# A change to a kernel

A Trainium2 kernel in raw Bass. Each change is traced through the code before it is run; then its result is given, and at the end why.

## The inputs

From the reference program:

~~~python
kernel_name = 'mk_prb_d2_jaxref_r8_4d9aff'
~~~

The reference program's inputs, by name, type and shape:

~~~text
L0_attn_x: float32 [4, 1024, 256]
L0_attn_w_dq: float32 [256, 96]
L0_attn_g_q: float32 [96]
L0_attn_w_uq: float32 [96, 3072]
L0_attn_w_dkv: float32 [256, 64]
L0_attn_w_kr: float32 [256, 64]
L0_attn_g_kv: float32 [64]
L0_attn_w_uk: float32 [64, 2048]
L0_attn_w_uv: float32 [64, 2048]
L0_attn_w_o: float32 [2048, 256]
L0_ffn_W0: float32 [1024, 256]
L0_ffn_bias0: float32 [1024]
L0_ffn_W1: float32 [256, 1024]
L0_ffn_bias1: float32 [256]
L1_attn_W_q: float32 [256, 256]
L1_attn_W_kv: float32 [256, 256]
L1_attn_W_o: float32 [256, 256]
L1_ffn_gate_w: float32 [256, 768]
L1_ffn_up_w: float32 [256, 768]
L1_ffn_down_w: float32 [768, 256]
L1_ffn_gate_scale: float32 [768]
L1_ffn_up_scale: float32 [768]
L1_ffn_down_scale: float32 [256]
~~~

## The kernel

This version passes the check below. Parts that the changes do not touch are left out, as marked.

~~~python
from contextlib import ExitStack
import concourse.bass as bass
from concourse import mybir
F32 = mybir.dt.float32
F16 = mybir.dt.float16
BF16 = mybir.dt.bfloat16
U32 = mybir.dt.uint32
ALU = mybir.AluOpType
ACT = mybir.ActivationFunctionType
AX_X = mybir.AxisListType.X
P = 128
HALF = 512
WUP = 64.0
WO1UP = 16.0
FDOWN = 1.0 / 64
LN_EPS = 1e-5
RMS_EPS = 1e-6
def two_layer_kernel(nc, a, out):
    B, S, D = a["x"].shape
    T = S // P
    QL, KL, ROPE = 96, 64, 64
    LAT = QL + KL + ROPE
    NP = a["w_pe"].shape[1]
    H = 2 * NP
# ... lines 25 to 28 left out
    DC = D // P
    STEPS = 2 * T
    TASKS = 3 * T
    LAST = NP // 2 - 1
    with ExitStack() as ctx:
        def sb(name, shape, dt):
            return ctx.enter_context(nc.sbuf_tensor(name, shape, dt))
        def sem(name):
            return ctx.enter_context(nc.semaphore(name))
        ps = ctx.enter_context(nc.psum_tensor("ps", [P, 8, HALF], F32))
# ... lines 39 to 72 left out
        kT_h, kT_l = [kTe_h, kTo_h], [kTe_l, kTo_l]
        v_h, v_l = (sb(f"v_{x}", [P, T, KL], F16) for x in "hl")
        negmax = sb("negmax", [P, STEPS], F32)
        rowsum = sb("rowsum", [P, STEPS], F32)
# ... lines 77 to 122 left out
        QT = reg_q[:, :].bitcast(F16).rearrange("p (r e j n) -> p r e j n", r=2, e=2, j=2)
# ... lines 124 to 139 left out
        N = {}
        def per_row(name, n):
            s = sem(name)
            N[id(s)] = n
            return s
# ... lines 145 to 184 left out
        q_mm = per_row("q_mm", 6 * NP)
        q_ev = per_row("q_ev", 6 * NP)
        q_add = per_row("q_add", 4 * NP)
        q_hi = per_row("q_hi", 4 * NP)
# ... lines 189 to 194 left out
        pt_lo = per_row("pt_lo", TASKS * NP)
        pv_done = per_row("pv_done", STEPS * NP)
        rinv_done = per_row("rinv_done", STEPS // 4 * NP)
        o_done = per_row("o_done", STEPS // 4 * NP)
        ot_tr = per_row("ot_tr", 2 * T)
        ot_hi = per_row("ot_hi", 2 * T)
        ot_lo = per_row("ot_lo", 2 * T)
        op_mm = per_row("op_mm", T)
        op_add = per_row("op_add", T)
        ff_mm = per_row("ff_mm", 2 * NF0)
        ff_act = per_row("ff_act", 2 * NF0)
        fe_mm = per_row("fe_mm", T)
        fe_ev = per_row("fe_ev", T)
        fe_add = per_row("fe_add", T)
        sp_mm = per_row("sp_mm", T)
        sp_cp = per_row("sp_cp", T)
        sp_sq = per_row("sp_sq", T)
        sp_ss = per_row("sp_ss", T)
        sp_sd = per_row("sp_sd", 1)
        sp_rr = per_row("sp_rr", 1)
        sp_n = per_row("sp_n", T)
        sp_run = per_row("sp_run", T - 2)
        g_mm = per_row("g_mm", 2 * NF1)
        u_mm = per_row("u_mm", 2 * NF1)
        g_act = per_row("g_act", 2 * NF1)
        fz_done = per_row("fz_done", 2 * NF1)
        f_hi = per_row("f_hi", 2 * NF1)
        f_lo = per_row("f_lo", 2 * NF1)
        cs_mm = per_row("cs_mm", T)
        cs_m = per_row("cs_m", T)
        cs_y = per_row("cs_y", 2 * T)
        yt_tr = per_row("yt_tr", T)
        yt_hi = per_row("yt_hi", T)
        yt_lo = per_row("yt_lo", T)
        l1_mm = per_row("l1_mm", T)
        l1_ev = per_row("l1_ev", T)
        def wait(eng, s, b, n):
            eng.wait_ge(s, b * N[id(s)] + n)
        def bank(i, n=HALF):
            return ps[:, i, 0:n]
        ORDER = [T - 1 - k // 2 if k % 2 == 0 else k // 2 for k in range(T)]
        def step_of(s):
            i = ORDER[s % T]
            return s % STEPS // T, i, 1 + (i >= T // 2)
        def o_slot(i):
            return {0: 0, 1: 1, T - 2: 2, T - 1: 3}.get(i, i - 2)
        def tasks_before(s):
            return 3 * (s // 2) + 2 * (s % 2)
        def first(dp):
            return isinstance(dp, int) and dp == 0
        def last(dp):
            return isinstance(dp, int) and dp == LAST
        Q_AT = {0: 0, 1: 1, 4: 2, 5: 3, 8: 4, 9: 5}
        QH_AT = {4: 0, 7: 1, 11: 2, 13: 3}
        AHEAD = {2: ([], [("turn", 0), ("turn", 1)]), 3: ([("turn", 2), ("turn", 3)], [("latent", 0), ("latent", 1)]),
                 4: ([("latent", 2), ("latent", 3)], [("latent", 4), ("latent", 5)]),
                 5: ([("latent", 6), ("latent", 7)], [("normal", 0)]),
                 6: ([("turn_latent", 0), ("turn_latent", 1)], [("turn_latent", 2), ("turn_latent", 3)]),
                 7: ([("turn_latent", 4), ("turn_latent", 5)], [("query", 0), ("query", 1)]),
                 8: ([("query", 2), ("query", 3), ("low", 0)], [("low", 1), ("query", 4), ("query", 5)]),
                 9: ([("low", 2)], [("low", 3)])}
        TURNS = [(0, 0), (1, 0), (0, 1), (0, 2), (1, 1), (1, 2)]
        CHUNK = 768
        ROUND = 7
        def round_float8(eng, ops, done, before, w, o, m, c):
            cs = slice(c * CHUNK, (c + 1) * CHUNK)
            w, o = w[:, cs], o[:, :, :].rearrange("p k n -> p (k n)")[:, cs]
            n = before * ROUND
            ops.tensor_scalar(m, m, 2.0 ** -6, 1.5 * 2.0 ** 20, ALU.max, ALU.mult).then_inc(done, 1)
            eng.wait_ge(done, n + 1)
            ops.tensor_tensor(w, w, m, ALU.add).then_inc(done, 1)
            eng.wait_ge(done, n + 2)
            ops.tensor_tensor(w, w, m, ALU.subtract).then_inc(done, 1)
            eng.wait_ge(done, n + 3)
            ops.tensor_tensor(m, w, w, ALU.mult).then_inc(done, 1)
            eng.wait_ge(done, n + 4)
            ops.tensor_scalar(m, m, 448.0 ** 2, 3e38, ALU.is_gt, ALU.mult).then_inc(done, 1)
            eng.wait_ge(done, n + 5)
            ops.tensor_scalar(m, m, 3e38, 0.0, ALU.mult, ALU.mult).then_inc(done, 1)
            eng.wait_ge(done, n + 6)
            ops.tensor_tensor(o, w, m, ALU.add).then_inc(done, 1)
            eng.wait_ge(done, n + 7)
        block = ctx.enter_context(nc.Block())
        @block.sync
        def _(sp):
            def load(done, *pairs):
                for dst, src in pairs:
                    sp.dma_start(dst, src).then_inc(done, 16)
            def flat_k(w, k):
                return w.rearrange("p (k n) -> p k n", k=k)
            def by_rows(w):
                return w.rearrange("(k p) n -> p k n", p=P)
            load(in_gate, (flat_k(s_gate, DC), by_rows(a["gate_w"])))
            load(in_small, (ident[:, :], a["consts"][0]), (s_mask, a["consts"][3]), (s_lat, a["w_lat"]),
                 (gq[:, :], a["g_q"]), (gkv[0:KL, :], a["g_kv"]), (gkv[KL:P, :], a["g_kv"]))
            sp.wait_ge(w_const, 1)
            load(in_small, (ge[0:KL, :], a["g_kv"]), (go[KL:P, :], a["g_kv"]))
            load(x_in, (xn, a["x"][0].rearrange("(t p) n -> p t n", p=P)))
            load(in_query, (s_uqT, a["w_uqT"]), (s_ukT, a["w_ukT"]),
                 (s_wq[:, :, 0, 64:128], a["w_pe"][:, :, 0, :]), (s_wq[:, :, 1, 0:64], a["w_pe"][:, :, 1, :]),
                 (s_wq[:, :, 2, 0:128], a["w_pe"][:, :, 2:4, :].rearrange("p r j n -> p r (j n)")))
            load(in_up, (flat_k(s_up, DC), by_rows(a["up_w"])))
            load(in_rot, (cos_t[:, :, :], a["cs"][0]), (sin_t[:, :, :], a["cs"][1]),
                 (st[:, :], a["rot"][2]), (ct_e[:, :], a["rot"][0]), (ct_o[:, :], a["rot"][1]))
            sp.wait_ge(w_mm, 1)
            load(in_down, (flat_k(s_down, NF1), by_rows(a["down_w"])))
# ... lines 301 to 309 left out
            def store(b):
                for t in range(T):
                    sp.wait_ge(row_free, b * T + t + 2)
                    sp.dma_start(out[b, t * P:(t + 1) * P, :], outb[:, t % 2, :]).then_inc(stored[t % 2], 16)
                for s in stored:
                    sp.wait_ge(s, b * (16 * T // 2) + 16 * T // 2)
# ... lines 316 to 322 left out
        def _(pe):
            def product3(o, l_h, l_l, r_h, r_l, start=True, stop=True):
                nc.tensor.matmul(o, l_h, r_h, start=start, stop=False)
                nc.tensor.matmul(o, l_h, r_l, start=False, stop=False)
                return nc.tensor.matmul(o, l_l, r_h, start=False, stop=stop)
            def fold_queries():
                pe.wait_ge(in_query, 16 * 5)
                for h in range(H):
                    mm = nc.tensor.matmul(ps[0:QL, h // 8, h % 8 * 64:h % 8 * 64 + 64], s_uqT[:, h, :], s_ukT[:, h, :],
                                          start=True, stop=True)
                mm.then_inc(w_mm, 1)
# ... lines 334 to 346 left out
            def fold_outputs(g, where):
                for r in range(2):
                    for e in range(2):
                        h = 4 * g + 2 * r + e
                        mm = nc.tensor.matmul(ps[64 * e:64 * e + 64, where, r * D:(r + 1) * D], s_uvT[:, h, :],
                                              s_wo[:, h, :], start=True, stop=True)
                mm.then_inc(w_mm, 1)
            def turn(b, L, g):
                wait(pe, L["xn"], b, 2 * g + 2)
                if g >= 2:
                    wait(pe, L["lo"], b, g - 1)
                for k in range(DC):
                    for j in range(2):
                        tr = nc.tensor.transpose(ps[:, 2 + g % 2, 256 * k + P * j:256 * k + P * j + P],
                                                 xn[:, 2 * g + j, k * P:(k + 1) * P], ident[:, :])
                tr.then_inc(L["tr"], 1)
            def latent(b, t):
                wait(pe, ln[0]["lo"], b, 4 if t < 2 else t // 2 + 1)
                if t >= 2:
                    wait(pe, lat_ev, b, t - 1)
                for k in range(DC):
                    tt = slice(t * P, (t + 1) * P)
                    mm = product3(bank(2 + t % 2, LAT), xT_h[:, k, tt], xT_l[:, k, tt], wlat_h[:, k, :],
                                  wlat_l[:, k, :], start=(k == 0), stop=(k == DC - 1))
                mm.then_inc(lat_mm, 1)
            def turn_latent(b, n):
                half, what = TURNS[n]
                if n == 0:
                    wait(pe, kq_n, b, 1)
                if n == 2:
                    wait(pe, k_rot, b, 1)
                if n >= 2:
                    wait(pe, kq_lo, b, n - 1)
                src, lo, w = ((qn, 0, QL), (kcat, 0, P), (kcat, 64, P))[what]
                for i in range(4):
                    tr = nc.tensor.transpose(ps[0:w, 2 + n % 2, P * i:P * i + P],
                                             src[:, 4 * half + i, lo:lo + w], ident[:, :])
                tr.then_inc(kq_tr, 1)
            def query(b, pair, j, where):
                half, r = 1 - j // 3, (2, 0, 1)[j % 3]
                hs = slice(HALF * half, HALF * half + HALF)
                product3(bank(where), wq_h[:, pair, r, :], wq_l[:, pair, r, :], qT_h[:, hs], qT_l[:, hs]).then_inc(q_mm, 1)
            def scores(b, dp, s):
                head, i, banks = step_of(s)
                r = s // STEPS
                if s % STEPS in (0, 1, T):
                    wait(pe, q_lo, b, 8 * dp + 4 * r + {0: 1, 1: 3, T: 4}[s % STEPS])
                if not (first(dp) and s < 2):
                    wait(pe, exp_done, b, dp * 2 * STEPS + s - 1)
                l_h, l_l = (QT[:, r, head, x, i * P:(i + 1) * P] for x in range(2))
                for c in range(banks):
                    w = min((i + 1) * P - c * HALF, HALF)
                    o = ps[:, 2 * (s % 2) + c, 0:w]
                    k_h, k_l = kT_h[head][:, c * HALF:c * HALF + w], kT_l[head][:, c * HALF:c * HALF + w]
                    mm = product3(o, l_h, l_l, k_h, k_l, stop=(c < banks - 1))
                    if c == banks - 1:
                        mm = nc.tensor.matmul(o[:, w - P:w], identb[:, :], maskb[:, :], start=False, stop=True)
                mm.then_inc(qk_done, 1)
            def turn_probs(b, dp, s):
                head, i, banks = step_of(s)
                wait(pe, exp_done, b, dp * 2 * STEPS + s + 1)
                for c in range(banks):
                    n = tasks_before(s) + c
                    if not (first(dp) and n < 3):
                        wait(pe, pt_lo, b, dp * 2 * TASKS + n - 2)
                    for j in range(4 * c, min(4 * c + 4, i + 1)):
                        tr = nc.tensor.transpose(ps[:, 3 + n % 3, (j - 4 * c) * P:(j - 4 * c + 1) * P],
                                                 prob[:, s % 4, j * P:(j + 1) * P], ident[:, :])
                    tr.then_inc(pt_ready, 1)
            def values(b, dp, s):
                head, i, banks = step_of(s)
                wait(pe, pt_lo, b, dp * 2 * TASKS + tasks_before(s + 1))
                if s % 4 == 0 and not (first(dp) and s == 0):
                    wait(pe, o_done, b, dp * 2 * (STEPS // 4) + s // 4)
                slot = o_slot(i)
                o = ps[:, 6, slot * KL:(slot + 1) * KL]
                for j in range(i + 1):
                    mm = product3(o, pT_h[:, s % 2, j * P:(j + 1) * P], pT_l[:, s % 2, j * P:(j + 1) * P],
                                  v_h[:, j, :], v_l[:, j, :], start=(j == 0), stop=(j == i))
                mm.then_inc(pv_done, 1)
            def double_pair(b, dp):
                for s in range(2 * STEPS):
                    scores(b, dp, s)
                    if not (first(dp) and s < 3):
                        turn_probs(b, dp, s - 3)
                    j = Q_AT.get(s % STEPS)
                    r = s // STEPS
                    if j is not None and not (last(dp) and r == 1):
                        wait(pe, q_ev, b, dp * 12 + 6 * r + 6 + j)
                        query(b, 2 * dp + r + 1, j, 7)
                    if not (first(dp) and s < 4):
                        values(b, dp, s - 4)
            def turn_out(b, t):
                for c in range(2):
                    if t >= 2:
                        wait(pe, ot_lo, b, 2 * (t - 2) + c + 1)
                    for j in range(4):
                        tr = nc.tensor.transpose(ps[:, 2 * (t % 2) + c, j * P:(j + 1) * P],
                                                 o_sb[:, t, (4 * c + j) * P:(4 * c + j + 1) * P], ident[:, :])
                    tr.then_inc(ot_tr, 1)
            def project(b, t):
                wait(pe, ot_lo, b, 2 * t + 2)
                if t >= 2:
                    wait(pe, op_add, b, t - 1)
                for r in range(NP):
                    rs_ = slice(r * P, (r + 1) * P)
                    mm = product3(bank(6 + t % 2, D), pT_h[:, t % 2, rs_], pT_l[:, t % 2, rs_], wb_h[:, r, :],
                                  wb_l[:, r, :], start=(r == 0), stop=(r == NP - 1))
                mm.then_inc(op_mm, 1)
            def hidden(b, n):
                half, f = n // NF0, n % NF0
                if n >= 2:
                    wait(pe, ff_act, b, n - 1)
                for k in range(DC):
                    for w in (w0_h, w0_l):
                        mm = nc.tensor.matmul(bank(4 + n % 2), w[:, k, f * P:(f + 1) * P],
                                              xT_h[:, k, half * HALF:(half + 1) * HALF],
                                              start=(k == 0 and w is w0_h), stop=(k == DC - 1 and w is w0_l))
                mm.then_inc(ff_mm, 1)
            def feed_out(b, t):
                wait(pe, ff_act, b, NF0 * (t // 4 + 1))
                if t < 2:
                    wait(pe, ot_lo, b, 2 * T)
                else:
                    wait(pe, fe_ev, b, t - 1)
                for f in range(NF0):
                    for w in (w1_h, w1_l):
                        mm = nc.tensor.matmul(bank(t % 2, D), dT[:, f, t * P:(t + 1) * P], w[:, f, :],
                                              start=(f == 0 and w is w1_h), stop=(f == NF0 - 1 and w is w1_l))
                mm.then_inc(fe_mm, 1)
            def spectra(b, t):
                wait(pe, ln[1]["lo"], b, t // 2 + 1)
                if t >= 2:
                    wait(pe, sp_sq, b, t - 1)
                for k in range(DC):
                    tt = slice(t * P, (t + 1) * P)
                    mm = product3(bank(4 + t % 2), xT_h[:, k, tt], xT_l[:, k, tt], wsp_h[:, k, :], wsp_l[:, k, :],
                                  start=(k == 0), stop=(k == DC - 1))
                mm.then_inc(sp_mm, 1)
            def gate_up(b, n):
                half, f = n // NF1, n % NF1
                if n >= 2:
                    wait(pe, g_act, b, n - 1)
                    wait(pe, fz_done, b, n - 1)
                for w, at, done in ((gate_w, 0, g_mm), (up_w, 2, u_mm)):
                    for k in range(DC):
                        for x in (xT_h, xT_l):
                            mm = nc.tensor.matmul(bank(at + n % 2), w[:, k, f * P:(f + 1) * P],
                                                  x[:, k, half * HALF:(half + 1) * HALF],
                                                  start=(k == 0 and x is xT_h), stop=(k == DC - 1 and x is xT_l))
                    mm.then_inc(done, 1)
            def cumulate(b, t):
                wait(pe, sp_n, b, t + 1)
                if t >= 2:
                    wait(pe, sp_run, b, t - 1)
                    wait(pe, cs_m, b, t - 1)
                mm = nc.tensor.matmul(bank(4 + t % 2, D), tri[:, :], spec[:, t, D:2 * D], start=True, stop=(t == 0))
                if t:
                    before = spec[:, 0, D:2 * D] if t == 1 else run[:, t, :]
                    mm = nc.tensor.matmul(bank(4 + t % 2, D), ones[:, :], before, start=False, stop=True)
                mm.then_inc(cs_mm, 1)
            def turn_prod(b, t):
                wait(pe, cs_y, b, 2 * t + 2)
                if t >= 2:
                    wait(pe, yt_lo, b, t - 1)
                for k in range(DC):
                    tr = nc.tensor.transpose(ps[:, 6 + t % 2, k * P:(k + 1) * P], prod[:, t % 2, k * P:(k + 1) * P],
                                             ident[:, :])
                tr.then_inc(yt_tr, 1)
            def outputs(b, t):
# ... lines 517 to 520 left out
                for k in range(DC):
                    product3(bank(t % 2, D), sT_h[:, t % 2, k, :], sT_l[:, t % 2, k, :], wo1_h[:, k, :], wo1_l[:, k, :],
                             start=(k == 0), stop=(k == DC - 1))
                for f in range(NF1):
                    for x in (fT_h, fT_l):
                        mm = nc.tensor.matmul(ps[:, t % 2, D:2 * D], x[:, f, t * P:(t + 1) * P], down_w[:, f, :],
                                              start=(f == 0 and x is fT_h), stop=(f == NF1 - 1 and x is fT_l))
                mm.then_inc(l1_mm, 1)
            def first_query(b, j):
                wait(pe, kq_lo, b, min(j + 5, 6))
                if j >= 2:
                    wait(pe, q_ev, b, j - 1)
                query(b, 0, j, 2 + j % 2)
            def ahead(b, items):
                for kind, n in items:
                    if kind == "turn":
                        turn(b, ln[0], n)
                    elif kind == "latent":
                        latent(b, n)
                    elif kind == "turn_latent":
                        turn_latent(b, n)
                    elif kind == "query":
                        first_query(b, n)
            def row(b, following):
                double_pair(b, 0)
                with pe.Fori(1, LAST) as dp:
                    double_pair(b, dp)
                double_pair(b, LAST)
                for s in range(2 * STEPS, 2 * STEPS + 4):
                    if s < 2 * STEPS + 3:
                        turn_probs(b, LAST, s - 3)
                    values(b, LAST, s - 4)
                wait(pe, o_done, b, NP * STEPS // 4)
                turn_out(b, 0)
                for t in range(T):
# ... lines 556 to 566 left out
                for t in range(T):
                    spectra(b, t)
                    if t == 2 or t == 3:
                        turn(b, ln[1], t)
                pe.wait_ge(w_qp, 3 * ROUND)
# ... lines 572 to 589 left out
                if following:
                    wait(pe, l1_ev, b, T)
                    wait(pe, v_lo, b + 1, 1)
                    wait(pe, q_ev, b + 1, 6)
            pe.wait_ge(in_small, 16 * 8)
            fold_queries()
# ... lines 596 to 612 left out
            wait(pe, v_lo, 0, 1)
            wait(pe, q_ev, 0, 6)
            with pe.Fori(0, B - 1) as b:
                row(b, True)
            row(B - 1, False)
        @block.scalar
        def _(act):
            def copy(o, i, **kw):
                return nc.scalar.activation(o, i, ACT.Copy, **kw)
            def fold_queries():
                act.wait_ge(in_query, 16 * 5)
                act.wait_ge(w_mm, 1)
                for e in range(2):
                    src = ps[0:QL, 0:2, :].rearrange("p c (r e n) -> p (c r) e n", e=2, n=64)[:, :, e, :]
                    copy(s_wq[:, :, e, 64 * e:64 * e + 64], src).then_inc(w_cp, 1)
                act.wait_ge(w_cp, 2)
                act.wait_ge(w_const, 3)
                copy(wq_h[:, :, :, :], s_wq, scale=gq[:, 0:1]).then_inc(w_hi, 1)
            def roots(b, L, half):
                wait(act, L["mv"], b, 4 * half + 4)
                hs = slice(4 * half, 4 * half + 4)
                nc.scalar.activation(sd[:, hs], mv[:, hs, 1], ACT.Sqrt, bias=eps[:, 0:1]).then_inc(L["sd"], 1)
            def normalise(b, half):
                wait(act, ln0_shift, b, half + 1)
                for t in range(4 * half, 4 * half + 4):
                    nc.scalar.activation(xn[:, t, :], xn[:, t, :], ACT.Identity, bias=shift[:, t:t + 1],
                                         scale=rstd[:, t:t + 1]).then_inc(ln[0]["xn"], 1)
            def turned(b, L, g):
                wait(act, L["tr"], b, g + 1)
                copy(xT_h[:, :, 256 * g:256 * g + 256], ps[:, 2 + g % 2, :].rearrange("p (k n) -> p k n", k=DC)).then_inc(L["hi"], 1)
            def latent(b, t):
                wait(act, lat_mm, b, t + 1)
                src = bank(2 + t % 2)
                nc.scalar.activation(qn[:, t, :], src[:, 0:QL], ACT.Square, accum_out=ss[:, 0, t:t + 1])
                nc.scalar.activation(kcat[:, t, 0:KL], src[:, QL:QL + KL], ACT.Square, accum_out=ss[:, 1, t:t + 1])
                copy(lat[:, t, :], src[:, 0:LAT]).then_inc(lat_ev, 1)
                if t == T - 1:
                    wait(act, lat_ev, b, T)
                    nc.scalar.activation(rs[:, 0, :], ss[:, 0, :], ACT.Sqrt, bias=eps[:, 1:2], scale=1.0 / QL)
                    nc.scalar.activation(rs[:, 1, :], ss[:, 1, :], ACT.Sqrt, bias=eps[:, 1:2], scale=1.0 / KL).then_inc(lat_sd, 1)
            def turn_latent(b, n):
                if n == 0:
                    wait(act, kq_n, b, 1)
                    copy(v_h[:, :, :], kcat[:, :, 0:KL]).then_inc(v_hi, 1)
                wait(act, kq_tr, b, n + 1)
                half, what = TURNS[n]
                hs = slice(HALF * half, HALF * half + HALF)
                if what == 0:
                    copy(qT_h[:, hs], ps[0:QL, 2 + n % 2, :]).then_inc(kq_hi, 1)
                elif what == 1:
                    copy(kTe_h[:, hs], bank(2 + n % 2), scale=ge[:, 0:1]).then_inc(kq_hi, 1)
                else:
                    copy(kTo_h[:, hs], bank(2 + n % 2), scale=go[:, 0:1]).then_inc(kq_hi, 1)
            def query_hi(b, before, r, i):
                half, e = 1 - i // 2, i % 2
                wait(act, q_add, b, before + i + 1)
                copy(QT[:, r, e, 0, half * HALF:(half + 1) * HALF], qt[1 + e][:, half, :]).then_inc(q_hi, 1)
            def exponent(b, dp, s):
                head, i, banks = step_of(s)
                wait(act, max_done, b, dp * 2 * STEPS + s + 1)
                if not (first(dp) and s < 4):
                    wait(act, pt_ready, b, dp * 2 * TASKS + tasks_before(s - 3))
                if s % 4 == 0 and not (first(dp) and s < STEPS):
                    wait(act, o_done, b, dp * 2 * (STEPS // 4) + s // 4 - STEPS // 4 + 1)
                w = (i + 1) * P
                sum_slot = s % STEPS // 4 * 4 + o_slot(i)
                nc.scalar.activation(prob[:, s % 4, 0:w], ps[:, 2 * (s % 2):2 * (s % 2) + banks, :].rearrange("p c n -> p (c n)")[:, 0:w],
                                     ACT.Exp, bias=negmax[:, s % STEPS:s % STEPS + 1],
                                     accum_out=rowsum[:, sum_slot:sum_slot + 1]).then_inc(exp_done, 1)
            def probs_hi(b, dp, s):
                head, i, banks = step_of(s)
                if not (first(dp) and s < 2):
                    wait(act, pv_done, b, dp * 2 * STEPS + s - 1)
                for c in range(banks):
                    n = tasks_before(s) + c
                    w = min((i + 1) * P - c * HALF, HALF)
                    wait(act, pt_ready, b, dp * 2 * TASKS + n + 1)
                    copy(pT_h[:, s % 2, c * HALF:c * HALF + w], bank(3 + n % 3, w)).then_inc(pt_hi, 1)
            def double_pair(b, dp):
                for s in range(2 * STEPS):
                    if not (first(dp) and s < 1):
                        exponent(b, dp, s - 1)
                    if not (first(dp) and s < 3):
                        probs_hi(b, dp, s - 3)
                    i, r = QH_AT.get(s % STEPS), s // STEPS
                    if i is not None and not (last(dp) and r == 1):
                        query_hi(b, dp * 8 + 4 * r + 4, 1 - r, i)
            def out_hi(b, t):
                for c in range(2):
                    if t >= 2 and c == 0:
                        wait(act, op_mm, b, t - 1)
                    wait(act, ot_tr, b, 2 * t + c + 1)
                    copy(pT_h[:, t % 2, c * HALF:(c + 1) * HALF], bank(2 * (t % 2) + c)).then_inc(ot_hi, 1)
            def gelu(b, n):
                half, f = n // NF0, n % NF0
                wait(act, ff_mm, b, n + 1)
                nc.scalar.activation(dT[:, f, half * HALF:(half + 1) * HALF], bank(4 + n % 2), ACT.Gelu,
                                     bias=bias0[:, f:f + 1], scale=1 / WUP).then_inc(ff_act, 1)
            def ahead(b, items):
                for kind, n in items:
                    if kind == "turn":
                        turned(b, ln[0], n)
                    elif kind == "latent":
                        latent(b, n)
                    elif kind == "turn_latent":
                        turn_latent(b, n)
                    elif kind == "low":
                        query_hi(b, 0, 0, n)
            def turned_prod(b, t):
                wait(act, yt_tr, b, t)
                if t >= 3:
                    wait(act, l1_mm, b, t - 2)
                copy(sT_h[:, (t - 1) % 2, :, :],
                     ps[:, 6 + (t - 1) % 2, 0:D].rearrange("p (k n) -> p k n", k=DC)).then_inc(yt_hi, 1)
            def row(b, following):
                double_pair(b, 0)
                with act.Fori(1, LAST) as dp:
                    double_pair(b, dp)
                double_pair(b, LAST)
                exponent(b, LAST, 2 * STEPS - 1)
                probs_hi(b, LAST, 2 * STEPS - 3)
                probs_hi(b, LAST, 2 * STEPS - 2)
                probs_hi(b, LAST, 2 * STEPS - 1)
                wait(act, pv_done, b, NP * STEPS)
                out_hi(b, 0)
# ... lines 738 to 745 left out
                for t in range(T):
                    if t == 1:
                        roots(b, ln[1], 1)
                    if t == 3 or t == 4:
                        turned(b, ln[1], t - 1)
                    wait(act, sp_mm, b, t + 1)
                    copy(spec[:, t, :], bank(4 + t % 2)).then_inc(sp_cp, 1)
                    if t >= 2:
                        wait(act, sp_ss, b, t - 1)
                    nc.scalar.activation(sq[:, t % 2, :], bank(4 + t % 2), ACT.Square).then_inc(sp_sq, 1)
                wait(act, sp_ss, b, T)
                nc.scalar.activation(rs2[:, :, :], ss2[:, :, :], ACT.Sqrt).then_inc(sp_sd, 1)
                for n in range(2 * NF1 + 1):
                    if n < 2 * NF1:
                        f = n % NF1
                        wait(act, g_mm, b, n + 1)
                        if n >= 2:
                            wait(act, fz_done, b, n - 1)
                        nc.scalar.activation(sil[:, n % 2, :], bank(n % 2), ACT.Silu, scale=gate_s[:, f:f + 1]).then_inc(g_act, 1)
                    if n:
                        half, f = (n - 1) // NF1, (n - 1) % NF1
# ... lines 767 to 813 left out
        def _(dve):
# ... lines 815 to 824 left out
            def split_weights(before, *parts):
                for n, (o, src, scale, h) in enumerate(parts):
                    dve.wait_ge(w_hi, before + n + 1)
                    stt(out=o, in0=src, scalar=scale, in1=h, op0=ALU.mult, op1=ALU.subtract).then_inc(w_lo, 1)
            def stats(b, L, t):
                src = xn if L is ln[0] else xb
                nc.vector.bn_stats(bnst[:, t, :], src[:, t, :]).then_inc(L["stat"], 1)
            def means(b, L, t):
                wait(dve, L["stat"], b, t + 1)
                nc.vector.memset(tick[:, t:t + 1], 0.0)
                nc.vector.bn_aggr(mv[:, t, :], bnst[:, t, :]).then_inc(L["mv"], 1)
            def normalise(b, L, half):
                wait(dve, L["sd"], b, half + 1)
                hs = slice(4 * half, 4 * half + 4)
                nc.vector.reciprocal(rstd[:, hs], sd[:, hs]).then_inc(L["rstd"], 1)
                wait(dve, L["rstd"], b, half + 1)
                if L is ln[0]:
                    stt(out=shift[:, hs], in0=mv[:, hs, 0], scalar=-1.0, in1=rstd[:, hs], op0=ALU.mult,
                        op1=ALU.mult).then_inc(ln0_shift, 1)
                    return
                for t in range(4 * half, 4 * half + 4):
                    ts(xn[:, t, :], xb[:, t, :], mv[:, t, 0:1], rstd[:, t:t + 1], ALU.subtract, ALU.mult).then_inc(L["xn"], 1)
            def turned_lo(b, L, g):
                wait(dve, L["hi"], b, g + 1)
                gs_ = slice(256 * g, 256 * g + 256)
                tt(xT_l[:, :, gs_], ps[:, 2 + g % 2, :].rearrange("p (k n) -> p k n", k=DC), xT_h[:, :, gs_],
                   ALU.subtract).then_inc(L["lo"], 1)
            def normal_latents(b):
                wait(dve, lat_sd, b, 1)
                nc.vector.reciprocal(rr[:, :, :], rs[:, :, :]).then_inc(lat_rr, 1)
                wait(dve, lat_rr, b, 1)
                tt(qn, lat[:, :, 0:QL], rr[:, 0, :].unsqueeze(2).broadcast_to([P, T, QL]), ALU.mult)
                kv_r = rr[:, 1, :].unsqueeze(2).broadcast_to([P, T, KL])
                tt(kcat[:, :, 0:KL], lat[:, :, QL:QL + KL], kv_r, ALU.mult).then_inc(kq_n, 1)
            def turn_latent(b, j):
                if j == 0:
                    wait(dve, v_hi, b, 1)
                    tt(v_l[:, :, :], kcat[:, :, 0:KL], v_h[:, :, :], ALU.subtract).then_inc(v_lo, 1)
                wait(dve, kq_hi, b, j + 1)
                half, what = TURNS[j]
                hs = slice(HALF * half, HALF * half + HALF)
                if what == 0:
                    tt(qT_l[:, hs], ps[0:QL, 2 + j % 2, :], qT_h[:, hs], ALU.subtract).then_inc(kq_lo, 1)
                else:
                    g, h_, l_ = ((ge, kTe_h, kTe_l), (go, kTo_h, kTo_l))[what - 1]
                    stt(out=l_[:, hs], in0=bank(2 + j % 2), scalar=g[:, 0:1], in1=h_[:, hs], op0=ALU.mult,
                        op1=ALU.subtract).then_inc(kq_lo, 1)
            def query_ev(b, before, j, where, lo_before=None):
                half = 1 - j // 3
                wait(dve, q_mm, b, before + j + 1)
                if j % 3 == 0 and lo_before is not None:
                    wait(dve, q_lo, b, lo_before + 2 * (j // 3) + 2)
                table = (st, ct_e, ct_o)[j % 3]
                tt(qt[j % 3][:, half, :], bank(where), table[:, half * HALF:(half + 1) * HALF], ALU.mult).then_inc(q_ev, 1)
            def first_query(b, j):
                query_ev(b, 0, j, 2 + j % 2)
                half, e = 1 - j // 3, j % 3 - 1
                if e >= 0:
                    wait(dve, q_ev, b, j + 1)
                    rows = slice(64, 128) if e == 0 else slice(0, 64)
                    tt(qt[1 + e][rows, half, :], qt[1 + e][rows, half, :], qt[0][rows, half, :], ALU.add).then_inc(q_add, 1)
            def first_low(b, i):
                half, e = 1 - i // 2, i % 2
                wait(dve, q_hi, b, i + 1)
                hs = slice(half * HALF, (half + 1) * HALF)
                tt(QT[:, 0, e, 1, hs], qt[1 + e][:, half, :], QT[:, 0, e, 0, hs], ALU.subtract).then_inc(q_lo, 1)
            def maxima(b, dp, s):
                head, i, banks = step_of(s)
                wait(dve, qk_done, b, dp * 2 * STEPS + s + 1)
                w = (i + 1) * P
                nc.vector.tensor_reduce(negmax[:, s % STEPS:s % STEPS + 1],
                                        ps[:, 2 * (s % 2):2 * (s % 2) + banks, :].rearrange("p c n -> p (c n)")[:, 0:w],
                                        AX_X, ALU.max, negate=True).then_inc(max_done, 1)
            def probs_lo(b, dp, s):
                head, i, banks = step_of(s)
                for c in range(banks):
                    n = tasks_before(s) + c
                    w = min((i + 1) * P - c * HALF, HALF)
                    wait(dve, pt_hi, b, dp * 2 * TASKS + n + 1)
                    cs = slice(c * HALF, c * HALF + w)
                    tt(pT_l[:, s % 2, cs], bank(3 + n % 3, w), pT_h[:, s % 2, cs], ALU.subtract).then_inc(pt_lo, 1)
            def sums(b, dp, s):
                wait(dve, exp_done, b, dp * 2 * STEPS + s + 1)
                nc.vector.reciprocal(rinv[:, s // 4 % 2, :], rowsum[:, s % STEPS - 3:s % STEPS + 1]).then_inc(rinv_done, 1)
            def out_ev(b, dp, s):
                head, i, banks = step_of(s)
                r = s // STEPS
                wait(dve, rinv_done, b, dp * 2 * (STEPS // 4) + s // 4 + 1)
                wait(dve, pv_done, b, dp * 2 * STEPS + s + 1)
                col = (2 * dp + r) * P + KL * head
                near = slice(1, 3) if 2 <= i < T - 2 else slice(0, 4, 3)
                tt(o_sb.rearrange("p (g v) n -> p g v n", v=2)[:, near, :, bass.ds(col, KL)],
                   bank(6, 4 * KL).rearrange("p (g v n) -> p g v n", g=2, v=2),
                   rinv[:, s // 4 % 2, :].rearrange("p (g v) -> p g v", v=2).unsqueeze(3).broadcast_to([P, 2, 2, KL]),
                   ALU.mult).then_inc(o_done, 1)
            def double_pair(b, dp):
                for s in range(2 * STEPS):
                    maxima(b, dp, s)
                    if s % 4 == 3 and not (first(dp) and s < 4):
                        out_ev(b, dp, s - 4)
                    if first(dp) and s == 3:
                        dve.wait_ge(row_free, b * T + 1)
                    if not (first(dp) and s < 3):
                        probs_lo(b, dp, s - 3)
                    if s % 4 == 2 and not (first(dp) and s < 6):
                        sums(b, dp, s - 3)
                    j, r = Q_AT.get(s % STEPS), s // STEPS
                    if j is not None and not (last(dp) and r == 1):
                        query_ev(b, dp * 12 + 6 * r + 6, j, 7, dp * 8 + 4 * r)
            def out_lo(b, t):
                for c in range(2):
                    wait(dve, ot_hi, b, 2 * t + c + 1)
                    cs = slice(c * HALF, (c + 1) * HALF)
                    tt(pT_l[:, t % 2, cs], bank(2 * (t % 2) + c), pT_h[:, t % 2, cs], ALU.subtract).then_inc(ot_lo, 1)
            def multiply(b, t):
                wait(dve, cs_mm, b, t + 1)
                if t >= 2:
                    wait(dve, yt_tr, b, t - 1)
                    wait(dve, cs_y, b, 2 * t - 2)
                c_ps = bank(4 + t % 2, D)
                tt(prod[:, t % 2, :], spec[:, t, 0:D], c_ps, ALU.mult)
                tt(cross[:, t % 2, 0, :], spec[:, t, 32:144], c_ps[:, 144:256], ALU.mult)
                tt(cross[:, t % 2, 1, :], spec[:, t, 144:256], c_ps[:, 32:144], ALU.mult).then_inc(cs_m, 1)
            def ahead(b, items):
                for kind, n in items:
                    if kind == "turn":
                        turned_lo(b, ln[0], n)
                    elif kind == "normal":
                        normal_latents(b)
                    elif kind == "turn_latent":
                        turn_latent(b, n)
                    elif kind == "query":
                        first_query(b, n)
                    elif kind == "low":
                        first_low(b, n)
            def row(b, following):
                double_pair(b, 0)
                with dve.Fori(1, LAST) as dp:
                    double_pair(b, dp)
                double_pair(b, LAST)
                probs_lo(b, LAST, 2 * STEPS - 3)
                probs_lo(b, LAST, 2 * STEPS - 2)
                probs_lo(b, LAST, 2 * STEPS - 1)
                sums(b, LAST, 2 * STEPS - 1)
                out_ev(b, LAST, 2 * STEPS - 1)
                out_lo(b, 0)
                dve.wait_ge(xb_in, b * 16 + 16)
                for t in range(T):
                    if t + 1 < T:
                        out_lo(b, t + 1)
                    wait(dve, op_mm, b, t + 1)
                    stt(out=xb[:, t, :], in0=bank(6 + t % 2, D), scalar=1 / WUP, in1=xb[:, t, :], op0=ALU.mult,
                        op1=ALU.add).then_inc(op_add, 1)
                for t in range(T):
                    wait(dve, fe_mm, b, t + 1)
                    if t >= 2:
                        wait(dve, fe_add, b, t - 1)
                    stt(out=e16[:, t % 2, :], in0=bank(t % 2, D), scalar=1 / WUP, in1=bias1[:, :], op0=ALU.mult,
                        op1=ALU.add).then_inc(fe_ev, 1)
                    wait(dve, fe_ev, b, t + 1)
                    tt(xb[:, t, :], xb[:, t, :], e16[:, t % 2, :], ALU.add).then_inc(fe_add, 1)
                    if t == 4:
                        normalise(b, ln[1], 0)
                    wait(dve, fe_add, b, t + 1)
                    stats(b, ln[1], t)
                    means(b, ln[1], t)
                    if t == 5:
                        turned_lo(b, ln[1], 0)
                        turned_lo(b, ln[1], 1)
                normalise(b, ln[1], 1)
                for t in range(T):
                    if t == 2 or t == 3:
                        turned_lo(b, ln[1], t)
                    wait(dve, sp_sq, b, t + 1)
                    nc.vector.tensor_reduce(ss2[:, t, :].rearrange("p (j h) -> p j h", j=2),
                                            sq[:, t % 2, :].rearrange("p (j c h) -> p j h c", j=2, h=16),
                                            AX_X, ALU.add).then_inc(sp_ss, 1)
                wait(dve, sp_sd, b, 1)
                nc.vector.reciprocal(rr2[:, :, :], rs2[:, :, :]).then_inc(sp_rr, 1)
                for n in range(2 * NF1 + 1):
                    if 2 * NF1 - 2 <= n < 2 * NF1:
                        multiply(b, n - (2 * NF1 - 2))
                    if n < 2 * NF1:
                        f = n % NF1
                        wait(dve, g_act, b, n + 1)
                        wait(dve, u_mm, b, n + 1)
                        if n >= 2:
                            wait(dve, f_lo, b, n - 1)
                        stt(out=fz[:, n % 2, :], in0=bank(2 + n % 2), scalar=up_s[:, f:f + 1], in1=sil[:, n % 2, :],
                            op0=ALU.mult, op1=ALU.mult).then_inc(fz_done, 1)
                    if n:
                        half, f = (n - 1) // NF1, (n - 1) % NF1
                        wait(dve, f_hi, b, n)
                        hs = slice(half * HALF, (half + 1) * HALF)
                        tt(fT_l[:, f, hs], fz[:, (n - 1) % 2, :], fT_h[:, f, hs], ALU.subtract).then_inc(f_lo, 1)
                    if following and 2 <= n <= T + 2:
                        t = n - 2
                        if t == 0:
# ... lines 1023 to 1027 left out
                for t in range(T + 2):
                    if 2 <= t < T:
                        multiply(b, t)
                    if 1 <= t <= T:
                        wait(dve, yt_hi, b, t)
                        tt(sT_l[:, (t - 1) % 2, :, :], ps[:, 6 + (t - 1) % 2, 0:D].rearrange("p (k n) -> p k n", k=DC),
                           sT_h[:, (t - 1) % 2, :, :], ALU.subtract).then_inc(yt_lo, 1)
                    if following and t < 2:
                        normalise(b + 1, ln[0], t)
                    if following and t in AHEAD:
                        ahead(b + 1, AHEAD[t][0])
                    if t >= 2:
# ... lines 1040 to 1043 left out
                        tt(fin[:, u % 2, 0, :], ps[:, u % 2, D:2 * D], down_s[:, :], ALU.mult)
                        stt(out=fin[:, u % 2, 1, :], in0=bank(u % 2, D), scalar=1 / WO1UP, in1=xb[:, u, :], op0=ALU.mult,
                            op1=ALU.add).then_inc(l1_ev, 1)
                    if following and t in AHEAD:
                        ahead(b + 1, AHEAD[t][1])
            def exponents(done, w, m, c):
                nc.vector.tensor_scalar(m.bitcast(U32), w[:, c * CHUNK:(c + 1) * CHUNK].bitcast(U32), 0x7F800000, None,
                                        ALU.bitwise_and).then_inc(done, 1)
            def round_chunk(before, w, o, m, c):
                exponents(w_xz, w, m, c)
                dve.wait_ge(w_xz, before + 1)
                round_float8(dve, nc.vector, w_qz, before, w, o, m, c)
# ... lines 1056 to 1106 left out
        def _(pool):
            tt = nc.gpsimd.tensor_tensor
            def pair_queries(b, pair, r, part):
                half = 1 - part
                wait(pool, q_lo, b, pair * 4 + 2 * part)
                for e in range(2):
                    wait(pool, q_ev, b, pair * 6 + 3 * part + 2 + e)
                    if e:
                        wait(pool, q_add, b, pair * 4 + 2 * part + 1)
# ... lines 1116 to 1123 left out
            def rotate_keys(b):
                wait(pool, lat_ev, b, T)
                x1, x2 = lat[:, :, QL + KL:QL + KL + 32], lat[:, :, QL + KL + 32:LAT]
                tt(ropet[:, 0, :, :], x1, cos_t[:, :, :], ALU.mult)
                tt(ropet[:, 1, :, :], x2, sin_t[:, :, :], ALU.mult)
                tt(ropet[:, 2, :, :], x1, sin_t[:, :, :], ALU.mult)
                tt(ropet[:, 3, :, :], x2, cos_t[:, :, :], ALU.mult).then_inc(rope_m, 1)
                wait(pool, lat_rr, b, 1)
                tt(kcat[:, :, P:P + KL], lat[:, :, QL:QL + KL], rr[:, 1, :].unsqueeze(2).broadcast_to([P, T, KL]), ALU.mult)
                wait(pool, rope_m, b, 1)
                tt(kcat[:, :, KL:KL + 32], ropet[:, 0, :, :], ropet[:, 1, :, :], ALU.subtract)
                tt(kcat[:, :, KL + 32:P], ropet[:, 2, :, :], ropet[:, 3, :, :], ALU.add).then_inc(k_rot, 1)
            def combine(b, t):
                wait(pool, cs_m, b, t + 1)
                p_ = prod[:, t % 2, :]
                tt(p_[:, 32:144], p_[:, 32:144], p_[:, 144:256], ALU.subtract).then_inc(cs_y, 1)
                wait(pool, cs_y, b, 2 * t + 1)
                tt(p_[:, 144:256], cross[:, t % 2, 0, :], cross[:, t % 2, 1, :], ALU.add).then_inc(cs_y, 1)
            def row(b, following):
                with pool.Fori(0, LAST) as dp:
                    for k in range(2):
                        for half in range(2):
# ... lines 1146 to 1162 left out
                for t in range(2, T + 2):
                    if t < T:
                        combine(b, t)
                    if t >= 2:
# ... lines 1167 to 1170 left out
                        tt(outb[:, u % 2, :], fin[:, u % 2, 0, :], fin[:, u % 2, 1, :], ALU.add).then_inc(row_free, 1)
                    if following and t == 5:
                        rotate_keys(b + 1)
                if following:
# ... lines 1175 to 1188 left out
_OUT = ((4, 1024, 256), "float32")
def _layout(i):
    import numpy as np
    H, NOPE, ROPE, VD, S, HD = 16, 128, 64, 128, 1024, 16
# ... lines 1193 to 1198 left out
    d = {
# ... lines 1200 to 1209 left out
        "bias1": np.tile(np.asarray(i["L0_ffn_bias1"]).reshape(1, 256), (128, 1)),
# ... lines 1211 to 1214 left out
        "down_s": np.tile(np.asarray(i["L1_ffn_down_scale"]).reshape(1, 256), (128, 1)),
# ... lines 1216 to 1247 left out
def kernel(**inputs):
    import concourse.bacc as _bacc
    from concourse import mybir as _mybir
    from concourse.bass_utils import run_bass_kernel_spmd as _run
    nc = _bacc.Bacc("TRN2", target_bir_lowering=False, num_devices=1)
    arrays = _layout(inputs)
    aps = {n: nc.dram_tensor(f"in_{n}", v.shape, _mybir.dt.from_np(v.dtype), kind="ExternalInput").ap()
           for n, v in arrays.items()}
    out = nc.dram_tensor("out_x", _OUT[0], _mybir.dt.float32, kind="ExternalOutput").ap()
    two_layer_kernel(nc, aps, out)
    r = _run(nc, [{f"in_{n}": v for n, v in arrays.items()}], core_ids=[0])
    return r.results[0]["out_x"]
~~~

## The check

Each version is built for the chip and then run in the instruction-level simulator with its race detector on. The run must end, and the outputs must be finite and agree with the reference within bounds. A version can fail by a data race, a semaphore race, a deadlock, NaN or inf, wrong values, a read of memory that it has not written, or a refusal by the build. The simulator fills memory that was never written with NaN and refuses most reads of bytes that still belong to an earlier tile. The race detector takes semaphore waits and drains, with what follows from them, as order. Queue order serves between TensorE's matmuls and transposes, except in the row-tile case below; on another engine it does not order a compute instruction's write after an earlier compute instruction's read, whatever the distance. It also counts as data races, when nothing orders them, two engines on one PSUM bank and 32-partition quadrant, reads included; two matmuls from different row tiles of one tiling mode into one bank and quadrant; and two Pool instructions in which different Q7 cores both read or both write the same 16 partitions, the cores being counted from each operand's start partition. A wait on an engine's compute instruction covers its earlier compute instructions. Most reads of SBUF or PSUM bytes last written under another tensor's name are refused, padding included.

## Change 1, to the kernel above

~~~diff
--- before.py
+++ after.py
@@ -416,9 +416,9 @@
             def values(b, dp, s):
                 head, i, banks = step_of(s)
                 wait(pe, pt_lo, b, dp * 2 * TASKS + tasks_before(s + 1))
-                if s % 4 == 0 and not (first(dp) and s == 0):
-                    wait(pe, o_done, b, dp * 2 * (STEPS // 4) + s // 4)
-                slot = o_slot(i)
+                if s % 4 == 0 and not (first(dp) and s < 8):
+                    wait(pe, o_done, b, dp * 2 * (STEPS // 4) + s // 4 - 1)
+                slot = 4 * (s // 4 % 2) + o_slot(i)
                 o = ps[:, 6, slot * KL:(slot + 1) * KL]
                 for j in range(i + 1):
                     mm = product3(o, pT_h[:, s % 2, j * P:(j + 1) * P], pT_l[:, s % 2, j * P:(j + 1) * P],
@@ -914,18 +914,18 @@
                 col = (2 * dp + r) * P + KL * head
                 near = slice(1, 3) if 2 <= i < T - 2 else slice(0, 4, 3)
                 tt(o_sb.rearrange("p (g v) n -> p g v n", v=2)[:, near, :, bass.ds(col, KL)],
-                   bank(6, 4 * KL).rearrange("p (g v n) -> p g v n", g=2, v=2),
+                   ps[:, 6, 4 * KL * (s // 4 % 2):4 * KL * (s // 4 % 2) + 4 * KL].rearrange("p (g v n) -> p g v n", g=2, v=2),
                    rinv[:, s // 4 % 2, :].rearrange("p (g v) -> p g v", v=2).unsqueeze(3).broadcast_to([P, 2, 2, KL]),
                    ALU.mult).then_inc(o_done, 1)
             def double_pair(b, dp):
                 for s in range(2 * STEPS):
                     maxima(b, dp, s)
-                    if s % 4 == 3 and not (first(dp) and s < 4):
-                        out_ev(b, dp, s - 4)
                     if first(dp) and s == 3:
                         dve.wait_ge(row_free, b * T + 1)
                     if not (first(dp) and s < 3):
                         probs_lo(b, dp, s - 3)
+                    if s % 4 == 3 and not (first(dp) and s < 4):
+                        out_ev(b, dp, s - 4)
                     if s % 4 == 2 and not (first(dp) and s < 6):
                         sums(b, dp, s - 3)
                     j, r = Q_AT.get(s % STEPS), s // STEPS
~~~

### Trace

1. The hunks, in order.
   - `values`: the `o_done` wait now skips `s < 8` in the first pair. Elsewhere its target falls by one group. The slot becomes `4 * (s // 4 % 2) + o_slot(i)`, all in PSUM bank 6.
   - `out_ev`: its PSUM input moves to the matching half of bank 6. Semaphores are unchanged.
   - DVE `double_pair`: `out_ev(b, dp, s - 4)` moves from before `probs_lo(b, dp, s - 3)` to after it.

2. Shapes. The output has 1024 rows, so T = 8, STEPS = 16 and STEPS // 4 = 4. KL = 64, so slots 0..7 span columns 0..511, exactly one bank. For s = 0..3, ORDER gives i = 7, 0, 6, 1 and o_slot gives 3, 0, 2, 1. For s = 4..7, i = 5, 2, 4, 3 and slots are 3, 0, 2, 1, plus 4. The `out_ev` slice starts at 256 * (s // 4 % 2): s = 3 reads columns 0..255 and s = 7 reads 256..511. Producer and consumer agree on the columns. The operand is fp32 PSUM on VectorE with one PSUM input, which is legal.

3. Does the first matmul of a new half damage the previous half? `start=(j == 0)` clears written-bits over the bank, not data. Each slot's accumulation ends before the next begins on the in-order PE, so no open group is hurt. The values stay right.

4. Are columns reused too early? For s = 8 the wait is `o_done` >= 8 // 4 - 1 = 1, meaning `out_ev(3)` is done, and half 0 is free. For a middle pair at dp = 2, s = 0 the target is 16 + 0 - 1 = 15; 16 groups came before, and the 15th is the last user of half 0. At s = 4 the target is 16, which frees half 1. Between rows, `wait(pe, o_done, b, NP * STEPS // 4)` drains all groups. The columns are safe.

5. Deadlock? DVE step 7 now runs `maxima(7)`, `probs_lo(4)`, `out_ev(3)`. `probs_lo(4)` needs `pt_hi`, and `probs_hi(4)` needs `pv_done` >= 3, given by `values(2)` at PE step 6. `out_ev(3)` needs `pv_done` >= 4, from `values(3)` at PE step 7, which needs `pt_lo` from `probs_lo(3)` at DVE step 6. No cycle forms.

6. The bank itself: may PE write half 1 while DVE reads half 0? `values(4)` writes columns 256..511 of bank 6 on all partitions, and `out_ev(3)` reads columns 0..255 of the same bank and quadrants. The Trainium skill's PSUM page says two engines on one bank and quadrant collide even at disjoint columns, so something must order this pair. For dp = 0, s = 4 the `o_done` wait is skipped. The remaining wait is `wait(pe, pt_lo, b, dp * 2 * TASKS + tasks_before(s + 1))` = 8, satisfied by the last task of `probs_lo(4)`.

7. Where does that increment sit? In the old order `out_ev(3)` preceded `probs_lo(4)` at DVE step 7, so `pt_lo` >= 8 would have covered the read. In the new order `probs_lo(4)` comes first, so `pt_lo` reaches 8 before `out_ev(3)` even starts.

8. Do earlier PE waits cover it? At PE step 8, `scores(8)` waits `exp_done` >= 7, hence `exponent(6)` and `maxima(6)`, in DVE step 6. `turn_probs(5)` waits `exp_done` >= 6 and, with n = 8, `pt_lo` >= 6, which is `probs_lo(3)`. `query` at j = 4 waits `q_ev` >= 10, the j = 3 evacuation at DVE step 5. ACT's `exponent` waits on `o_done` only from s = 16 in the first pair. None reaches `out_ev(3)`.

9. The opposite direction: does `out_ev(3)` come before or after `values(4)` by its own waits? It waits `rinv_done` >= 1 and `pv_done` >= 4, the latter being `values(3)`. Neither includes `values(4)`. The pair is unordered both ways.

10. A middle pair, dp = 1, s = 0: the target is 8 + 0 - 1 = 7, while group 7 (the eighth) may still be being read. `probs_lo(0)` at step 3 again precedes that `out_ev`. The same conflict repeats at every group change.

11. The rest. `rinv` halves are rewritten by `sums(11)` after `exp_done` >= 12, which follows `max_done` from `maxima(11)`, later in the DVE queue than `out_ev(3)`; that closes. Left-out lines hold none of the waits in steps 6 to 9.

12. Forecast: columns, values and progress hold, but splitting one bank into halves does not separate engines. PE's `values(4)` against DVE's `out_ev(3)` in bank 6 is the first fault, a PSUM bank conflict reported as a data race.

Verdict before the run: it fails with a data race (chance of passing: 4 in 100).

### Result

The version failed with a data race.

~~~text
PsumBankConflict: PSUM bank conflict (core 0): PE WRITE(ps) and the earlier DVE READ(ps) both use PSUM bank 6, partitions 0-31, and nothing orders them: the earlier instruction is DVE instruction #126 and engine PE is only synchronized with DVE instructions through #125.
Prior Instruction I-12960 : DVE TensorTensor wait:S[pv_done]>=R[DVE_tmp_12884] out=[dt.float32@reg_o_set:[[8192, 128], [6144, 2], [1024, 2], [1, 64]]] in=[dt.float32@ps_set+3072:[[4096, 128], [1, 256]], dt.float32@rinv_set:[[8, 128], [1, 4], [0, 64]]] op=AluOpType.mult  update:S[o_done]++1
Current Instruction I-639 :  PE Matmult wait:S[pt_lo]>=R[PE_tmp_636] out=[dt.float32@ps_set+3520:[[4096, 128], [1, 64]]] in=[dt.float16@v_h_set:[[512, 128], [1, 64]], dt.float16@reg_t_set:[[4096, 128], [1, 128]]] start_tensor_calc=True stop_tensor_calc=False tile_size=(128, 128) tile_position=(0, 0) 
~~~

## Why change 1 failed

Another version passed the same check. Against the failing version (the hunks that bear on the fault; one other is left out):

~~~diff
--- before.py
+++ after.py
@@ -244,8 +244,9 @@
             return isinstance(dp, int) and dp == 0
         def last(dp):
             return isinstance(dp, int) and dp == LAST
-        Q_AT = {0: 0, 1: 1, 4: 2, 5: 3, 8: 4, 9: 5}
-        QH_AT = {4: 0, 7: 1, 11: 2, 13: 3}
+        Q_AT = {1: 0, 2: 1, 5: 2, 6: 3, 9: 4, 10: 5}
+        Q_BANK = (6, 6, 7, 7, 6, 6)
+        QH_AT = {4: 0, 8: 1, 12: 2, 14: 3}
         AHEAD = {2: ([], [("turn", 0), ("turn", 1)]), 3: ([("turn", 2), ("turn", 3)], [("latent", 0), ("latent", 1)]),
                  4: ([("latent", 2), ("latent", 3)], [("latent", 4), ("latent", 5)]),
                  5: ([("latent", 6), ("latent", 7)], [("normal", 0)]),
@@ -416,10 +417,14 @@
             def values(b, dp, s):
                 head, i, banks = step_of(s)
                 wait(pe, pt_lo, b, dp * 2 * TASKS + tasks_before(s + 1))
-                if s % 4 == 0 and not (first(dp) and s < 8):
-                    wait(pe, o_done, b, dp * 2 * (STEPS // 4) + s // 4 - 1)
-                slot = 4 * (s // 4 % 2) + o_slot(i)
-                o = ps[:, 6, slot * KL:(slot + 1) * KL]
+                g, r = s // 4, s // STEPS
+                if s % 4 == 0:
+                    if not (first(dp) and g < 2):
+                        wait(pe, o_done, b, dp * 2 * (STEPS // 4) + g - 1)
+                    if g % 4 < 3 and not (last(dp) and r == 1):
+                        wait(pe, q_ev, b, dp * 12 + 6 * r + 6 + 2 * (g % 4 + 1))
+                slot = o_slot(i)
+                o = ps[:, 6 + g % 2, slot * KL:(slot + 1) * KL]
                 for j in range(i + 1):
                     mm = product3(o, pT_h[:, s % 2, j * P:(j + 1) * P], pT_l[:, s % 2, j * P:(j + 1) * P],
                                   v_h[:, j, :], v_l[:, j, :], start=(j == 0), stop=(j == i))
@@ -432,8 +437,11 @@
                     j = Q_AT.get(s % STEPS)
                     r = s // STEPS
                     if j is not None and not (last(dp) and r == 1):
-                        wait(pe, q_ev, b, dp * 12 + 6 * r + 6 + j)
-                        query(b, 2 * dp + r + 1, j, 7)
+                        if j % 2:
+                            wait(pe, q_ev, b, dp * 12 + 6 * r + 6 + j)
+                        elif j == 4 or not (first(dp) and r == 0):
+                            wait(pe, o_done, b, dp * 2 * (STEPS // 4) + 4 * r + j // 2 - 1)
+                        query(b, 2 * dp + r + 1, j, Q_BANK[j])
                     if not (first(dp) and s < 4):
                         values(b, dp, s - 4)
             def turn_out(b, t):
@@ -914,23 +922,23 @@
                 col = (2 * dp + r) * P + KL * head
                 near = slice(1, 3) if 2 <= i < T - 2 else slice(0, 4, 3)
                 tt(o_sb.rearrange("p (g v) n -> p g v n", v=2)[:, near, :, bass.ds(col, KL)],
-                   ps[:, 6, 4 * KL * (s // 4 % 2):4 * KL * (s // 4 % 2) + 4 * KL].rearrange("p (g v n) -> p g v n", g=2, v=2),
+                   bank(6 + s // 4 % 2, 4 * KL).rearrange("p (g v n) -> p g v n", g=2, v=2),
                    rinv[:, s // 4 % 2, :].rearrange("p (g v) -> p g v", v=2).unsqueeze(3).broadcast_to([P, 2, 2, KL]),
                    ALU.mult).then_inc(o_done, 1)
             def double_pair(b, dp):
                 for s in range(2 * STEPS):
                     maxima(b, dp, s)
+                    if s % 4 == 0 and not (first(dp) and s < 8):
+                        out_ev(b, dp, s - 5)
                     if first(dp) and s == 3:
                         dve.wait_ge(row_free, b * T + 1)
                     if not (first(dp) and s < 3):
                         probs_lo(b, dp, s - 3)
-                    if s % 4 == 3 and not (first(dp) and s < 4):
-                        out_ev(b, dp, s - 4)
                     if s % 4 == 2 and not (first(dp) and s < 6):
                         sums(b, dp, s - 3)
                     j, r = Q_AT.get(s % STEPS), s // STEPS
                     if j is not None and not (last(dp) and r == 1):
-                        query_ev(b, dp * 12 + 6 * r + 6, j, 7, dp * 8 + 4 * r)
+                        query_ev(b, dp * 12 + 6 * r + 6, j, Q_BANK[j], dp * 8 + 4 * r)
             def out_lo(b, t):
                 for c in range(2):
                     wait(dve, ot_hi, b, 2 * t + c + 1)
~~~

The message pairs a DVE `TensorTensor` reading `ps_set+3072`, 256 columns, with a PE `Matmult` writing `ps_set+3520`. 6 * 512 = 3072, so the read is half 0 of bank 6. 3520 - 3072 = 448 = 7 * 64, so the write is slot 7, which `values` reaches with s = 4 (i = 5, `o_slot` 3, plus 4). The pair is therefore likely `out_ev(3)` and `values(4)`.

`values(4)` skips its `o_done` wait and keeps only `pt_lo` >= 8. The last task of `probs_lo(4)` supplies that increment, and the change queues `out_ev(3)` directly behind it. This fits "DVE instruction #126" against "only synchronized ... through #125". In the kernel before the change, `o_done` >= `s // 4` ordered the two.

The rule is in the stated check, and the Trainium skill's PSUM page has it too: two engines on one bank and quadrant collide even at disjoint columns. The repair uses `6 + g % 2` in `values` and `bank(6 + s // 4 % 2, 4 * KL)` in `out_ev`; `Q_BANK` and the new `q_ev` and `o_done` waits let the queries share both banks. That removes the shared bank, a cure and not a silencing. By the same page a chip overlap raises `PSUM_COLLISION` and spoils reads; not run.

The trace in hindsight. The forecast was right. Steps 6 and 7 decided it: `pt_lo` >= 8 ends at `probs_lo(4)`, and the moved `out_ev(3)` comes after it. The recount gives the same numbers: `tasks_before(5)` = 8, slot 7 for s = 4, `exp_done` >= 7, `q_ev` >= 10, target 15 at dp = 2. One detail of step 6 is false: `values(4)` alone writes slot 7, columns 448..511, while 256..511 is the range of the whole group s = 4..7; the bank is the same, so the forecast stands. The result settles step 8's claim that no other PE wait reaches `out_ev(3)`. Step 10's repetition in later pairs is not shown by this message. No finding rested on left-out lines.

To carry over. When a PSUM buffer is doubled inside one bank and a wait is relaxed, check order per bank and quadrant, not per column. When a reader moves behind another instruction on its queue, recheck which waits had covered it through that instruction.
